# A change to a kernel

A Trainium2 kernel in raw Bass. Each change is traced through the code before it is run; then its result is given, and at the end why.

## The inputs

From the reference program:

~~~python
kernel_name = 'mk_early_fusion_d1_tok_img768_r4_0e612b'
~~~

The reference program's inputs, by name, type and shape:

~~~text
x: float32 [32, 3, 224, 224]
txt: float32 [32, 77, 192]
L0_tok_W: float32 [192, 3, 16, 16]
L0_tok_b: float32 [192]
L0_attn_dw_w: float32 [192, 1, 9]
L0_attn_pw_w: float32 [12, 16, 16]
L0_attn_pw_b: float32 [192]
L0_attn_ak_w: float32 [12, 9, 16]
L0_attn_ak_b: float32 [108]
L0_attn_pt_w: float32 [192, 192]
L0_attn_pt_b: float32 [192]
L0_ffn_Wg: float32 [192, 8]
L0_ffn_W1: float32 [8, 192, 1024]
L0_ffn_W2: float32 [8, 512, 192]
~~~

## The kernel

This version passes the check below. Parts that the changes do not touch are left out, as marked.

~~~python
import numpy as np
import concourse.bass as bass
from concourse import mybir
from contextlib import ExitStack
B, CIN, IMG, PATCH = 32, 3, 224, 16
GRID = IMG // PATCH
CURVE = 16
TI, TT, D = CURVE * CURVE, 77, 192
L = TI + TT
KC = CIN * PATCH * PATCH // 128
H, IPG, K = 12, 16, 9
PAD = (K - 1) // 2
D2 = D - 128
HA = 128 // IPG
HB = H - HA
E, TOPK, HID = 8, 2, 512
CAP = int(1.2 * B * L / E)
SLOT_TILE, CHUNK = 640, 128
# ... lines 19 to 27 left out
CT = [128, 128, TT]
ROW = 2 * D + H * K
SEG, R = 16, 21
LROWS = SEG * R + 2 * PAD
GIMG = 128 // SEG
NG = B // GIMG
RL = L - (SEG - 1) * R
SL = 7
NSL = R // SL
BIG = 1e30
NIT = NG + 1
# ... lines 39 to 45 stand in the diff
    rows = nc.dram_tensor("token_rows", (B, LROWS, ROW), fp32, kind="Internal").ap()
    xslots = nc.dram_tensor("expert_inputs", (NS, XW), u16, kind="Internal").ap()
    def wait(eng, sem, value):
        if isinstance(value, int) and value <= 0:
            return
        eng.wait_ge(sem, value)
# ... lines 52 to 54 left out
    with top:
# ... lines 56 to 59 left out
        sb, _, sem = allocator(top)
# ... lines 61 to 63 left out
        with st:
            sb, pb, sem = allocator(st)
            idn = sb("identity", [128, 128])
# ... lines 67 to 84 left out
            mv = sb("mean_var", [128, 6, 2])
            rs = sb("rstd", [128, 2, 6])
            tmp6 = sb("tmp6", [128, 2, 6])
# ... lines 88 to 95 stand in the diff
            kmax = sb("kmax", [128, R * H])
            ksum = sb("ksum", [128, R * H])
            krec = sb("krec", [128, R * H])
            prod = [sb(f"prod{n}", [128, SL * D]) for n in range(2)]
            xrow = sb("slot_rows", [128, R, XW], u16)
            xrow16 = xrow[:, :, :].bitcast(fp16)
            stats2 = sb("stats2", [128, R, 6])
# ... lines 103 to 111 stand in the diff
            lg, lg2, eq = sb("lg", [128, R, E]), sb("lg2", [128, R, E]), sb("eq", [128, R, E])
            m12, i12 = sb("m12", [128, TOPK, R]), sb("i12", [128, TOPK, R])
            oh = sb("onehot", [128, TOPK * E, R])
            ohv = sb("onehot_valid", [128, TOPK * E, R])
# ... lines 116 to 123 left out
            bankT = [pb(f"bankT{c}") for c in range(2)]
            bankK = [pb(f"bankK{c}") for c in range(2)]
            bankV = pb("bankV")
            bankN = pb("bankN")
# ... lines 128 to 130 left out
            fill_done = sem("fill_done")
            x_loaded = [sem(f"x_loaded{u}") for u in range(2)]
            txt_loaded = [sem(f"txt_loaded{u}") for u in range(2)]
            row_stored = [sem(f"row_stored{u}") for u in range(2)]
            conv_w_ready = sem("conv_w_ready")
            h_ready = sem("h_ready")
# ... lines 137 to 140 left out
            pool_step2 = sem("pool_step2")
# ... lines 142 to 145 left out
            key_ready = sem("key_ready")
            ca_done = sem("ca_done")
            v_ready = sem("v_ready")
# ... lines 149 to 161 stand in the diff
            h_stored = sem("h_stored")
            block = st.enter_context(nc.Block())
# ... lines 164 to 175 stand in the diff
                return isinstance(it, int) and it == n
            def turns_of(eng, body, peel):
                for it in range(peel):
# ... lines 179 to 182 left out
            def last_pair(it, q):
                return first(it, NG - 1) and q == PPI - 1
            @block.sync
            def _(sp):
                def load_x(j, u):
                    sp.dma_start(xb[u][:, :, :], x[bass.ds(4 * j + 2 * u, 2), :, :].rearrange("b p f -> p b f"))\
                      .then_inc(x_loaded[u], 16)
                def load_txt(j, u):
                    wait(sp, row_stored[u], 64 * j)
# ... lines 192 to 194 left out
                def store(j, u):
                    p = 2 * j + u
                    sp.wait_ge(v_evac, 3 * p + 3)
                    sp.wait_ge(kern_evac, 3 * p + 3)
                    for m in range(2):
                        img = rows[bass.ds(2 * p + m, 1), :, :]
                        sp.dma_start(img[:, PAD:PAD + TI, :].rearrange("b (c p) f -> p (b c) f", p=128),
# ... lines 202 to 237 stand in the diff
                load_x(0, 1)
# ... lines 239 to 266 stand in the diff
                    nc.gpsimd.memset(cst[:, k, :], c).then_inc(cst_set, 1)
                pool.wait_ge(zeroed, 1)
                for v in range(2):
                    nc.gpsimd.iota(empty[v][:, :, :].bitcast(i32)[:, :, META // 2:META // 2 + 1],
# ... lines 271 to 273 left out
                def layer_norm(mean, var, tmp, res, n, sem_, at):
                    TTn = nc.gpsimd.tensor_tensor
                    TTn(tmp[:, 0, :], var, cst[:, 1, 0:n], ALU.add).then_inc(sem_, 1)
                    pool.wait_ge(sem_, at + 1)
                    TTn(res[:, 0, :], tmp[:, 0, :], cst[:, 0, 0:n], ALU.pow).then_inc(sem_, 1)
                    pool.wait_ge(sem_, at + 2)
                    TTn(tmp[:, 1, :], mean, res[:, 0, :], ALU.mult).then_inc(sem_, 1)
                    pool.wait_ge(sem_, at + 3)
                    TTn(res[:, 1, :], tmp[:, 1, :], cst[:, 2, 0:n], ALU.mult).then_inc(sem_, 1)
                def pair_norm(p):
# ... lines 284 to 300 stand in the diff
                        nc.gpsimd.indirect_dma_start(
                            out=xslots[:, :], out_offset=bass.IndirectOffsetOnAxis(ap=idx[:, k, r:r + 1], axis=0),
                            in_=xrow[:, r, :], in_offset=None, bounds_check=NS - 1, oob_is_err=False)\
                            .then_inc(scattered, 16)
                    if part == 2:
                        pool.wait_ge(scattered, 16 * NSC * (g + 1))
# ... lines 307 to 319 stand in the diff
                    body(it)
                body(NG - 1)
                body(NIT - 1)
# ... lines 323 to 325 left out
            def _(act):
                act.wait_ge(zeroed, 1)
                act.dma_start(rows[:, 0:PAD, :], zeros[0:B, :].unsqueeze(1).to_broadcast([B, PAD, ROW]))\
                   .then_inc(fill_done, 16)
                tail = LROWS - PAD - L
                act.dma_start(rows[:, PAD + L:LROWS, :], zeros[0:B, :].unsqueeze(1).to_broadcast([B, tail, ROW]))\
                   .then_inc(fill_done, 16)
                act.dma_start(out[N:N + 2 * SLOT_TILE, :].rearrange("(p j) d -> p j d", p=CHUNK),
                              zeros[0:CHUNK, 0:D].unsqueeze(1).to_broadcast([CHUNK, 2 * SLOT_TILE // CHUNK, D]))\
                   .then_inc(fill_done, 16)
                act.wait_ge(empty_set, 2)
                tiles = xslots.rearrange("(e t p j) f -> e p t (j f)", t=TPE, p=CHUNK, e=E)
                for e in range(E):
                    for v in range(2):
                        act.dma_start(tiles[e][:, v::2, :], empty[v][:, :, :].rearrange("p j f -> p (j f)").unsqueeze(1)
                                      .to_broadcast([CHUNK, (TPE + 1 - v) // 2, SLOT_TILE // CHUNK * XW]))\
                           .then_inc(fill_done, 16)
                def normalise(p, u):
                    act.wait_ge(pool_step, NPOOL * (p + 1))
                    wait(act, tq_ready, 3 * p - 3)
                    for c in (0, 1, 2):
                        for m in range(2):
                            parts = [(0, 0, D)] if m == 0 else [(2 * 128, 0, 128), (D, 128, D2)]
                            for to, ch, n in parts:
                                last = nc.scalar.activation(
                                    qn[u][:, c, to:to + n], rowb[u][:, c, m, D + ch:D + ch + n], ACT.Identity,
                                    bias=rs[:, 1, 2 * c + m:2 * c + m + 1], scale=rs[:, 0, 2 * c + m:2 * c + m + 1])
                    last.then_inc(qn_ready, 1)
                def tiles_out(p, u):
                    for t in range(3):
                        act.wait_ge(tq_ready, 3 * p + t + 1)
                        if t == 0:
                            wait(act, ca_done, 3 * p - 3)
                        nc.scalar.copy(qT[u][:, t, PAD:PAD + L], bankT[(u + t) % 2][:, 0:L]).then_inc(qT_done, 1)
                def scores_out(p, j, u):
                    for c in range(3):
                        act.wait_ge(kern_ready, 3 * p + c + 1)
                        if c == 0:
                            wait(act, row_stored[u], 64 * j)
                        T = CT[c]
                        nc.scalar.copy(rowb[u][0:T, c, :, 2 * D:2 * D + HA * K],
                                       bankN[0:T, 0:2 * HA * K].rearrange("p (m k) -> p m k", m=2))
# ... lines 368 to 394 stand in the diff
                        if q == 3 and groups:
# ... lines 396 to 408 stand in the diff
                    body(it)
                body(NG - 1)
                body(NIT - 1)
            @block.vector
            def _(dve):
# ... lines 414 to 422 left out
                V.memset(zeros[:, :], 0.0).then_inc(zeroed, 1)
                dve.wait_ge(const_loaded, NCONST)
                V.tensor_copy(idn16[:, :], idn[:, :])
                for t in range(2):
                    for k in range(K):
                        last = V.tensor_scalar(conv_w[:, t, k, :], pw_sb[:, t, :], dw_sb[:, t, k:k + 1], None, ALU.mult)
                last.then_inc(conv_w_ready, 1)
                def norm(p, j, u):
                    wait(dve, row_stored[u], 64 * j)
                    for c in range(2):
                        dve.wait_ge(h_ready, 2 * p + c + 1)
# ... lines 434 to 439 left out
                    for c in (2, 0, 1):
                        for m in range(2):
                            last = V.bn_stats(stats[:, 2 * c + m, :], rowb[u][:, c, m, D:2 * D])
                    last.then_inc(stats_done, 1)
                    dve.wait_ge(stats_done, p + 1)
                    wait(dve, pool_step, NPOOL * p)
                    settled(dve)
                    for n in range(6):
                        last = V.bn_aggr(mv[:, n, :], stats[:, n, :])
                    last.then_inc(aggr_done, 1)
                def attend(p, u, t):
                    dve.wait_ge(key_ready, 3 * p + t + 1)
                    wait(dve, kern_ready, 3 * p - 3)
# ... lines 453 to 455 left out
                    T = CT[t]
# ... lines 457 to 466 left out
                    return counted[0]
                def after(g, k):
# ... lines 469 to 475 stand in the diff
                    a = done(V.tensor_reduce(kmax[:, :], kb[:, :, :], AX.X, ALU.max))
                    after(g, a)
                    V.tensor_tensor(kb[:, :, :], kb[:, :, :], kmax[:, :].unsqueeze(2).to_broadcast([128, R * H, K]),
                                    ALU.subtract).then_inc(sc_ready, 1)
                def softmax_end(g):
                    dve.wait_ge(sc_exp, g + 1)
                    a = done(V.tensor_reduce(ksum[:, :], kb[:, :, :], AX.X, ALU.add))
                    after(g, a)
                    a = done(V.reciprocal(krec[:, :], ksum[:, :]))
                    after(g, a)
                    a = done(V.tensor_tensor(kb[:, :, :], kb[:, :, :],
                                             krec[:, :].unsqueeze(2).to_broadcast([128, R * H, K]), ALU.mult))
                    after(g, a)
                def window(g, s):
                    acc = hg[:, SL * s:SL * (s + 1), :].rearrange("p a d -> p (a d)")
                    made, added = {}, {}
                    def mult(k):
                        if k >= 2:
                            after(g, added[k - 2])
                        made[k] = done(V.tensor_tensor(
                            prod[k % 2][:, :].rearrange("p (a d) -> p a d", d=IPG),
                            vx[:, (SL * s + k) * D:(SL * s + k + SL) * D].rearrange("p (a d) -> p a d", d=IPG),
                            kb[:, SL * s * H:SL * (s + 1) * H, k:k + 1].to_broadcast([128, SL * H, IPG]), ALU.mult))
                    def add(k):
# ... lines 500 to 520 stand in the diff
                    dve.wait_ge(lg_ready, g + 1)
                    a = done(V.tensor_copy(lg[:, :, :], bankN[:, 0:R * E].rearrange("p (r e) -> p r e", e=E)))
                    revv = rev[:, :].rearrange("p (r e) -> p r e", e=E)
# ... lines 524 to 545 left out
                    V.tensor_tensor(gap[:, :], m12[:, 1, :], m12[:, 0, :], ALU.subtract).then_inc(gap_ready, 1)
# ... lines 547 to 553 left out
                def places(g):
# ... lines 555 to 566 left out
                    dve.sem_inc(pre_read, 1)
# ... lines 568 to 588 left out
                    wait(dve, rows_sent, g)
# ... lines 590 to 594 left out
                    a = done(V.tensor_scalar(tid[:, :], tid[:, :], float(GIMG * L), None, ALU.add))
                norm(0, 0, 0)
# ... lines 597 to 621 stand in the diff
                    body(it)
                with dve.Fori(2, NIT - 2) as it:
# ... lines 624 to 627 left out
            def _(pe):
                T_ = nc.tensor
                def patch(p, j, u):
                    pe.wait_ge(x_loaded[u], 16 * (j + 1))
                    for c in range(2):
                        wait(pe, h_in_rows, 2 * p + c - 1)
                        for m in range(2):
                            for kc in range(KC):
                                mm = T_.matmul(bankH[c][:, m * D:(m + 1) * D],
                                               xb[u][:, m, kc * TI + c * 128:kc * TI + c * 128 + 128],
                                               wp_sb[:, kc, :], start=(kc == 0), stop=(kc == KC - 1))
                        mm.then_inc(h_ready, 1)
                def transposes(p, u):
                    pe.wait_ge(qn_ready, p + 1)
                    for t in range(3):
                        wait(pe, qT_done, 3 * p + t - 1)
                        for c in range(3):
                            T = CT[c]
                            mm = T_.transpose(bankT[(u + t) % 2][:, c * 128:c * 128 + T],
                                              qn[u][0:T, c, TILE_AT[t]:TILE_AT[t] + 128], idn[0:T, 0:T])
                        mm.then_inc(tq_ready, 1)
                def conv(p, u, t):
                    pe.wait_ge(qT_done, 3 * p + t + 1)
                    wait(pe, ca_done, 3 * p + t - 1)
                    for k in range(K):
                        mm = T_.matmul(bankK[(u + t) % 2][:, 0:L], conv_w[:, t // 2, k, :],
                                       qT[u][:, t, k:k + L], start=(k == 0), stop=(k == K - 1))
                    mm.then_inc(key_ready, 1)
                def values(p, u, c):
                    pe.wait_ge(qT_done, 3 * p + 3)
                    wait(pe, v_evac, 3 * p + c)
                    T, lo = CT[c], PAD + 128 * c
                    T_.matmul(bankV[0:T, 0:D], qT[u][:, 0, lo:lo + T], ptA_sb[:, :], start=True, stop=False)
                    T_.matmul(bankV[0:T, D:2 * D], qT[u][:, 1, lo:lo + T], ptA_sb[:, :], start=False, stop=False)
                    T_.matmul(bankV[0:T, 0:2 * D], qT[u][:, 2, lo:lo + T], ptB_sb[:, :], start=False, stop=True)\
                      .then_inc(v_ready, 1)
                def scores(p, u, c):
                    pe.wait_ge(ca_done, 3 * p + 3)
                    wait(pe, kern_evac, 3 * p + c)
                    T, n = CT[c], HA * K
                    for t in range(3):
                        mm = T_.matmul(bankN[0:T, t * n:(t + 1) * n], ca[u][:, t, 128 * c:128 * c + T],
# ... lines 670 to 696 stand in the diff
                    pe.wait_ge(v_evac, 3 * p + c)
                    T_.matmul(bankV[:, 0:16], low_sb[:, :], cnt[:, :], start=True, stop=True)
                    T_.matmul(bankV[:, 16:32], ones[:, 0:128], cnt[:, :], start=True, stop=True).then_inc(pre_ready, 1)
# ... lines 700 to 705 stand in the diff
                        logits(it - 1, 2 * NPAIR // 2 - 1)
                        counts_before(it - 1, NPAIR, 0)
# ... lines 708 to 728 stand in the diff
                for it in range(2):
                    body(it)
                with pe.Fori(2, NIT - 2) as it:
# ... lines 732 to 735 left out
        with st:
            sb, pb, sem = allocator(st)
            NJ, NCH = HID // 128, SLOT_TILE // CHUNK
# ... lines 739 to 743 left out
            NMETA = 5
# ... lines 745 to 781 left out
            def _(sp):
                def load_w(e):
                    for dst, src in ((wstage[:, 0:F1], W1[bass.ds(e, 1), 0:128, :].rearrange("e p f -> p (e f)")),
# ... lines 785 to 788 left out
                        sp.dma_start(dst, src).then_inc(w_loaded, 16)
                def body(i):
                    for t in range(BODY):
                        n, ee = BODY * i + t, t // TPE
                        wait(sp, xt_ready, n - 1)
                        wait(sp, meta_done, n - 1)
                        sp.dma_start(xin[t % 2][:, :, :], xslots[bass.ds(n * SLOT_TILE, SLOT_TILE), :]
                                     .rearrange("(p j) f -> p j f", j=NCH)).then_inc(xin_loaded[t % 2], 16)
                        if t % TPE == 1 and not (is_last(i) and ee == 1):
                            e = 2 * i + ee + 1
                            wait(sp, w_high, e)
                            wait(sp, w_low, e)
# ... lines 801 to 804 left out
            def _(pool):
                def body(i):
                    for t in range(BODY):
                        n, v = BODY * i + t, t % 2
                        pool.wait_ge(y_evac, NG2 * (n + 1))
                        if t % TPE == 0:
                            for v2 in range(2):
                                wait(pool, added[v2], adds(v2, i, t))
# ... lines 813 to 821 left out
            def _(act):
# ... lines 823 to 859 left out
            def _(dve):
# ... lines 861 to 881 left out
                def body(i):
                    for t in range(BODY):
# ... lines 884 to 889 left out
                        for lo, hi, k in parts:
                            last = V.tensor_scalar(wsl[t % NMETA][lo:hi, :],
# ... lines 892 to 921 left out
            def _(pe):
                T_ = nc.tensor
                def tr(i, t):
# ... lines 925 to 928 left out
                    for c in range(NCH):
                        for at, ch in ((0, 0), (SLOT_TILE, 128), (2 * SLOT_TILE, LOA)):
                            b, col = divmod(at + c * CHUNK, BX)
                            mm = T_.transpose(bankX[b][:, col:col + CHUNK], xin[v][:, c, ch:ch + 128].bitcast(fp16),
                                              idn16[:, :])
                    mm.then_inc(xt_ready, 1)
                def up(i, t):
# ... lines 936 to 941 left out
                    for j in range(NJ):
                        for m in range(2):
                            high, both, low = (xT[v][:, q * SLOT_TILE + m * HALF:q * SLOT_TILE + (m + 1) * HALF] for q in range(3))
                            for half, bank, ready, free in ((1, bankG, gate_ready, silu_done), (0, bankU, up_ready, prod_done)):
                                wait(pe, free, NU * n + 2 * j + m - 1)
                                lo = half * HID + j * 128
# ... lines 948 to 954 left out
                def down(i, t):
                    n, v, ee = BODY * i + t, t % 2, t // TPE
                    pe.wait_ge(lo_done, NJ * n + NJ)
                    for b in range(NG2):
                        wait(pe, y_evac, NG2 * n + b - 1)
                        for c in range(2 * b, min(2 * b + 2, NCH)):
                            cs = slice(c * CHUNK, (c + 1) * CHUNK)
                            o = bankY[(NG2 * t + b) % 2][:, (c % 2) * D:(c % 2 + 1) * D]
                            for j in range(NJ):
# ... lines 964 to 966 left out
                                mm = T_.matmul(o, hl[v][:, j, cs], wh[ee][:, ws], start=False, stop=(j == NJ - 1))
                        mm.then_inc(y_ready, 1)
# ... lines 969 to 994 left out
def _layout(a):
# ... lines 996 to 1013 left out
    ptt = np.asarray(a["L0_attn_pt_w"]).T
    ptBl = np.zeros((128, 2 * D), f)
    ptBl[:D2, :D] = ptt[128:]
# ... lines 1017 to 1022 stand in the diff
    slotbase = np.broadcast_to(np.array([e * CAPE + k * CAPK - 1 for k in range(TOPK) for e in range(E)]), (128, 16))
# ... lines 1024 to 1030 stand in the diff
    }
def kernel(**inputs):
    import concourse.bacc as _bacc
# ... lines 1034 to 1044 left out
~~~

## The check

Each version is built for the chip and then run in the instruction-level simulator with its race detector on. The run must end, and the outputs must be finite and agree with the reference within bounds. A version can fail by a data race, a semaphore race, a deadlock, NaN or inf, wrong values, a read of memory that it has not written, or a refusal by the build. The simulator fills memory that was never written with NaN and refuses most reads of bytes that still belong to an earlier tile.

## Change 1, to the kernel above

~~~diff
--- before.py
+++ after.py
@@ -39,7 +39,7 @@
 LOB, LOA, META = D, D + D2, 2 * D
 XW = META + 8
 WSCALE = 64.0
-def build(nc, x, txt, wpatch, tokb, dw, pw, pwb, akA, akB, akb, ptA, ptB, ptb, wg, W1, W2,
+def build(nc, x, txt, wpatch, tokb, dw, pw, pwb, akA, akB, akb, ptA, ptB, ptb, wg, wgpair, W1, W2,
           ident, lower, revrank, valid, slotbase, tokid, out):
     fp32, fp16, i32, u16 = mybir.dt.float32, mybir.dt.float16, mybir.dt.int32, mybir.dt.uint16
     ALU, ACT, AX = mybir.AluOpType, mybir.ActivationFunctionType, mybir.AxisListType
@@ -88,8 +88,7 @@
             cst = sb("pool_constants", [128, 3, R])
             zeros = sb("zeros", [128, ROW])
             empty = [sb(f"empty_slots{v}", [CHUNK, SLOT_TILE // CHUNK, XW], u16) for v in range(2)]
-            vx = sb("values_or_normed", [128, (R + 2 * PAD) * D])
-            xn = vx[:, 0:R * D].rearrange("p (r d) -> p r d", d=D)
+            vx = sb("window_values", [128, (R + 2 * PAD) * D])
             kb = sb("kb", [128, R * H, K])
             hg = sb("hidden_group", [128, R, D])
             akb_sb = sb("akb_sb", [128, H * K])
@@ -103,9 +102,8 @@
             mv2 = sb("mean_var2", [128, R, 2])
             rs2 = sb("rstd2", [128, 2, R])
             tmp21 = sb("tmp21", [128, 2, R])
-            xTa = [sb(f"xTa{n}", [128, 3 * 128]) for n in range(2)]
-            xTb = [sb(f"xTb{n}", [D2, 3 * 128]) for n in range(2)]
-            wgA, wgB = sb("wgA", [128, E]), sb("wgB", [D2, E])
+            xTr = [sb(f"xTr{n}", [128, 3 * 128]) for n in range(2)]
+            wgA, wgP, wgC = sb("wgA", [128, E]), sb("wgP", [128, 2 * E]), sb("wgC", [128, E])
             low_sb, ones = sb("lower_sb", [128, 128]), sb("ones", [128, TOPK * E * R])
             rev, val, tid = sb("rev", [128, R * E]), sb("val", [128, R]), sb("token_numbers", [128, R])
             sbase = sb("sbase", [128, TOPK * E])
@@ -149,13 +147,15 @@
             v_evac = sem("v_evac")
             kern_ready = sem("kern_ready")
             kern_evac = sem("kern_evac")
-            g_loaded = sem("g_loaded")
+            vk_loaded = sem("vk_loaded")
+            hg_loaded = sem("hg_loaded")
             step = sem("vector_step")
             sc_ready, sc_exp = sem("sc_ready"), sem("sc_exp")
             window_done = sem("window_done")
             aggr2_done = sem("aggr2_done")
             xn_ready, xh_ready, xl_ready = sem("xn_ready"), sem("xh_ready"), sem("xl_ready")
             tr_ready, tr_evac, lg_ready, lg_read = sem("tr_ready"), sem("tr_evac"), sem("lg_ready"), sem("lg_read")
+            routed = sem("routed")
             gap_ready, ex_ready = sem("gap_ready"), sem("ex_ready")
             cnt_ready, pre_ready, pre_read = sem("cnt_ready"), sem("pre_ready"), sem("pre_read")
             idx_ready, scattered, rows_sent = sem("idx_ready"), sem("scattered"), sem("rows_sent")
@@ -164,12 +164,14 @@
             CONSTS = [(idn[:, :], ident), (wp_sb[:, :, :], wpatch), (tokb_sb[:, :], tokb), (dw_sb[:, :, :], dw),
                       (pw_sb[:, :, :], pw), (pwb_sb[:, :], pwb), (akA_sb[:, :], akA), (akB_sb[:, :], akB),
                       (ptA_sb[:, :], ptA), (ptB_sb[:, :], ptB), (ptb_sb[:, :], ptb),
-                      (akb_sb[:, :], akb), (wgA[:, :], wg[0:128, :]), (wgB[:, :], wg[128:D, :]), (low_sb[:, :], lower),
+                      (akb_sb[:, :], akb), (wgA[:, :], wg[0:128, :]), (wgP[:, :], wgpair), (wgC[:, :], wg[D2:D, :]), (low_sb[:, :], lower),
                       (rev[:, :], revrank), (val[:, :], valid), (sbase[:, :], slotbase), (tid[:, :], tokid)]
             NCONST = 16 * len(CONSTS)
             NFILL = 3 + 2 * E
             NPOOL = 4
-            NQ = R // 3
+            PAIRS = [min(2 * n, R - 2) for n in range(-(-R // 2))]
+            NQ = len(PAIRS)
+            GI3 = 2 * (GIMG // 2 - 1)
             NSC = TOPK * R
             PPI = GIMG // 2
             def first(it, n=0):
@@ -202,36 +204,42 @@
                                      rowb[u][:, 0:2, m, :]).then_inc(row_stored[u], 16)
                         sp.dma_start(img[:, PAD + TI:PAD + L, :].rearrange("b p f -> p (b f)"),
                                      rowb[u][0:TT, 2, m, :]).then_inc(row_stored[u], 16)
-                def load_group(g):
-                    for u in range(2):
-                        sp.wait_ge(row_stored[u], 64 * (2 * g + 2))
-                    wait(sp, tr_ready, NQ * g)
-                    wait(sp, xh_ready, g)
-                    wait(sp, xl_ready, g)
-                    wait(sp, h_stored, 16 * 2 * GIMG * g)
-                    for m in range(GIMG):
+                def load_vk(g, lo, hi):
+                    sp.wait_ge(row_stored[0], 64 * (2 * g + 2 if hi > 4 else 2 * g + 1))
+                    sp.wait_ge(row_stored[1], 64 * (2 * g + 2 if hi > 6 else 2 * g + 1))
+                    wait(sp, window_done, NSL * g)
+                    for m in range(lo, hi):
                         seg = rows[bass.ds(g * GIMG + m, 1), :, :]
                         ps = slice(m * SEG, (m + 1) * SEG)
                         body = seg[:, PAD:PAD + SEG * R, :].rearrange("b (s r) f -> (b s) r f", r=R)
+                        sp.dma_start(kb[ps, :, :].rearrange("p (r h) k -> p r (h k)", h=H),
+                                     body[:, :, 2 * D:ROW]).then_inc(vk_loaded, 16)
                         sp.dma_start(vx[ps, 0:R * D].rearrange("p (r d) -> p r d", d=D),
                                      seg[:, 0:SEG * R, 0:D].rearrange("b (s r) f -> (b s) r f", r=R))\
-                          .then_inc(g_loaded, 16)
+                          .then_inc(vk_loaded, 16)
                         sp.dma_start(vx[ps, R * D:(R + 2 * PAD) * D].rearrange("p (r d) -> p r d", d=D),
                                      seg[:, 2 * PAD:2 * PAD + SEG * R, 0:D]
                                      .rearrange("b (s r) f -> (b s) r f", r=R)[:, R - 2 * PAD:R, :])\
-                          .then_inc(g_loaded, 16)
-                        sp.dma_start(hg[ps, :, :], body[:, :, D:2 * D]).then_inc(g_loaded, 16)
-                        sp.dma_start(kb[ps, :, :].rearrange("p (r h) k -> p r (h k)", h=H),
-                                     body[:, :, 2 * D:ROW]).then_inc(g_loaded, 16)
-                def store_group(g):
-                    sp.wait_ge(window_done, g + 1)
+                          .then_inc(vk_loaded, 16)
+                def load_hidden(g):
+                    wait(sp, tr_ready, NQ * g)
+                    wait(sp, xh_ready, NSL * g)
+                    wait(sp, xl_ready, NSL * g)
+                    for m in range(GIMG):
+                        seg = rows[bass.ds(g * GIMG + m, 1), :, :]
+                        sp.dma_start(hg[m * SEG:(m + 1) * SEG, :, :],
+                                     seg[:, PAD:PAD + SEG * R, D:2 * D].rearrange("b (s r) f -> (b s) r f", r=R))\
+                          .then_inc(hg_loaded, 16)
+                def store_slice(g, s):
+                    sp.wait_ge(window_done, NSL * g + s + 1)
                     full = (SEG - 1) * R
                     for m in range(GIMG):
                         dst = out[bass.ds((g * GIMG + m) * L, L), :]
-                        sp.dma_start(dst[0:full, :].rearrange("(s r) d -> s r d", r=R),
-                                     hg[m * SEG:(m + 1) * SEG - 1, :, :]).then_inc(h_stored, 16)
-                        sp.dma_start(dst[full:L, :].rearrange("(s r) d -> s r d", r=RL),
-                                     hg[(m + 1) * SEG - 1:(m + 1) * SEG, 0:RL, :]).then_inc(h_stored, 16)
+                        sp.dma_start(dst[0:full, :].rearrange("(s r) d -> s r d", r=R)[:, s * SL:(s + 1) * SL, :],
+                                     hg[m * SEG:(m + 1) * SEG - 1, s * SL:(s + 1) * SL, :]).then_inc(h_stored, 16)
+                        n = min((s + 1) * SL, RL) - s * SL
+                        sp.dma_start(dst[full + s * SL:full + s * SL + n, :].unsqueeze(0),
+                                     hg[(m + 1) * SEG - 1:(m + 1) * SEG, s * SL:s * SL + n, :]).then_inc(h_stored, 16)
                 load_x(0, 0)
                 for dst, src in CONSTS:
                     sp.dma_start(dst, src).then_inc(const_loaded, 16)
@@ -239,28 +247,39 @@
                 sp.wait_ge(zeroed, 1)
                 for u in range(2):
                     load_txt(0, u)
+                sp.wait_ge(h_ready, 2)
+                load_x(1, 0)
                 def body(it):
-                    if not first(it):
-                        if first(it, 1):
-                            sp.wait_ge(fill_done, 16 * NFILL)
-                        load_group(it - 1)
+                    pairs, groups = not first(it, NIT - 1), not first(it)
                     for q in range(PPI):
-                        if not first(it, NIT - 1):
+                        if pairs:
                             j, u = 2 * it + q // 2, q % 2
+                            if not (first(it, NG - 1) and q >= 1):
+                                sp.wait_ge(h_ready, 2 * (PPI * it + q + 1) + 2)
+                                load_x(j + 1 + u, 1 - u)
+                            if q == 3:
+                                if first(it):
+                                    sp.wait_ge(fill_done, 16 * NFILL)
+                                load_vk(it, 0, GI3)
+                        if groups and q == 1:
+                            store_slice(it - 1, 0)
+                        if pairs:
                             store(j, u)
                             if not (first(it, NG - 1) and q >= 2):
-                                sp.wait_ge(h_ready, 2 * (2 * j + u) + 2)
-                                load_x(j + 1, u)
                                 load_txt(j + 1, u)
-                        if q == 2 and not first(it):
-                            store_group(it - 1)
+                        if groups and q == 1:
+                            store_slice(it - 1, 1)
+                        if groups and q == 2:
+                            store_slice(it - 1, 2)
+                    if pairs:
+                        load_vk(it, GI3, GIMG)
+                        load_hidden(it)
                 for it in range(2):
                     body(it)
                 with sp.Fori(2, NIT - 2) as it:
                     body(it)
                 body(NG - 1)
                 body(NIT - 1)
-                sp.wait_ge(h_stored, 16 * 2 * B)
             @block.gpsimd
             def _(pool):
                 for k, c in enumerate((-0.5, EPS, -1.0)):
@@ -284,17 +303,21 @@
                     pool.wait_ge(aggr_done, p + 1)
                     wait(pool, qn_ready, p)
                     layer_norm(mv[:, :, 0], mv[:, :, 1], tmp6, rs, 6, pool_step, NPOOL * p)
-                def group_norm(g):
-                    pool.wait_ge(aggr2_done, g + 1)
-                    layer_norm(mv2[:, :, 0], mv2[:, :, 1], tmp21, rs2, R, pool_step2, NPOOL * g)
-                    pool.wait_ge(xh_ready, g + 1)
-                    nc.gpsimd.tensor_tensor(xrow16[:, :, LOB:LOA], xn[:, :, 128:D], xrow16[:, :, 128:D], ALU.subtract)
-                    nc.gpsimd.tensor_tensor(xrow16[:, :, LOA:META], xn[:, :, 0:128], xrow16[:, :, 0:128], ALU.subtract)\
+                def group_norm(g, s):
+                    ss = slice(s * SL, (s + 1) * SL)
+                    pool.wait_ge(aggr2_done, NSL * g + s + 1)
+                    layer_norm(mv2[:, ss, 0], mv2[:, ss, 1], tmp21[:, :, ss], rs2[:, :, ss], SL, pool_step2,
+                               NPOOL * (NSL * g + s))
+                def low_parts(g, s):
+                    ss = slice(s * SL, (s + 1) * SL)
+                    pool.wait_ge(xh_ready, NSL * g + s + 1)
+                    nc.gpsimd.tensor_tensor(xrow16[:, ss, LOB:LOA], hg[:, ss, 128:D], xrow16[:, ss, 128:D], ALU.subtract)
+                    nc.gpsimd.tensor_tensor(xrow16[:, ss, LOA:META], hg[:, ss, 0:128], xrow16[:, ss, 0:128], ALU.subtract)\
                         .then_inc(xl_ready, 1)
                 def scatter(g, part):
                     if part == 0:
                         pool.wait_ge(idx_ready, g + 1)
-                        pool.wait_ge(xl_ready, g + 1)
+                        pool.wait_ge(xl_ready, NSL * g + NSL)
                         settled(pool)
                     for n in range(part * NSC // 3, (part + 1) * NSC // 3):
                         k, r = n // R, n % R
@@ -307,13 +330,24 @@
                         pool.sem_inc(rows_sent, 1)
                 pair_norm(0)
                 def body(it):
+                    older = not first(it) and not first(it, 1)
                     for q in range(PPI):
+                        g = it - 1
+                        if older and q < 2:
+                            scatter(it - 2, 2 * q)
+                        if q == 1 and not first(it):
+                            group_norm(g, 0)
                         if not first(it, NIT - 1) and not last_pair(it, q):
                             pair_norm(PPI * it + q + 1)
-                        if q < 3 and not first(it) and not first(it, 1):
-                            scatter(it - 2, q)
+                        if older and q == 0:
+                            scatter(it - 2, 1)
+                        if q == 1 and not first(it):
+                            group_norm(g, 1)
+                            low_parts(g, 0)
                         if q == 2 and not first(it):
-                            group_norm(it - 1)
+                            low_parts(g, 1)
+                            group_norm(g, 2)
+                            low_parts(g, 2)
                 for it in range(2):
                     body(it)
                 with pool.Fori(2, NIT - 2) as it:
@@ -368,27 +402,33 @@
                         nc.scalar.copy(rowb[u][0:T, c, :, 2 * D + HA * K:ROW],
                                        bankN[0:T, 2 * HA * K:2 * H * K].rearrange("p (m k) -> p m k", m=2))\
                           .then_inc(kern_evac, 1)
-                def normalise_group(g):
-                    act.wait_ge(pool_step2, NPOOL * (g + 1))
-                    for r in range(R):
-                        last = nc.scalar.activation(xn[:, r, :], hg[:, r, :], ACT.Identity,
+                def normalise_slice(g, s):
+                    act.wait_ge(pool_step2, NPOOL * (NSL * g + s + 1))
+                    act.wait_ge(h_stored, 16 * 2 * GIMG * (NSL * g + s + 1))
+                    for r in range(s * SL, (s + 1) * SL):
+                        last = nc.scalar.activation(hg[:, r, :], hg[:, r, :], ACT.Identity,
                                                     bias=rs2[:, 1, r:r + 1], scale=rs2[:, 0, r:r + 1])
                     last.then_inc(xn_ready, 1)
-                    act.wait_ge(xn_ready, g + 1)
-                    wait(act, rows_sent, g)
-                    nc.scalar.copy(xrow16[:, :, 0:D], xn[:, :, :]).then_inc(xh_ready, 1)
+                    act.wait_ge(xn_ready, NSL * g + s + 1)
+                    if s == 0:
+                        wait(act, rows_sent, g)
+                    ss = slice(s * SL, (s + 1) * SL)
+                    nc.scalar.copy(xrow16[:, ss, 0:D], hg[:, ss, :]).then_inc(xh_ready, 1)
                 def routing_out(g):
                     for n in range(NQ):
                         act.wait_ge(tr_ready, NQ * g + n + 1)
-                        wait(act, lg_ready, g)
-                        nc.scalar.copy(xTa[n % 2][:, :], bankT[0][:, 0:384])
-                        nc.scalar.copy(xTb[n % 2][:, :], bankT[1][0:D2, 0:384]).then_inc(tr_evac, 1)
+                        if n == 0:
+                            wait(act, lg_ready, g)
+                        if n > 1:
+                            act.wait_ge(routed, NQ * g + n - 1)
+                        nc.scalar.copy(xTr[n % 2][:, :], bankT[n % 2][:, 0:384]).then_inc(tr_evac, 1)
                 def body(it):
+                    pairs, groups = not first(it, NIT - 1), not first(it)
                     for q in range(PPI):
                         p, j, u = PPI * it + q, 2 * it + q // 2, q % 2
-                        pairs, groups = not first(it, NIT - 1), not first(it)
-                        if pairs:
-                            tiles_out(p, u)
+                        more = pairs and not last_pair(it, q)
+                        if more:
+                            normalise(p + 1, 1 - u)
                         if q == 0 and groups:
                             act.wait_ge(sc_ready, it)
                             nc.scalar.activation(kb[:, :, :], kb[:, :, :], ACT.Exp).then_inc(sc_exp, 1)
@@ -396,13 +436,17 @@
                             routing_out(it - 1)
                             act.wait_ge(gap_ready, it)
                             nc.scalar.activation(ex[:, :], gap[:, :], ACT.Exp).then_inc(ex_ready, 1)
+                        if more:
+                            tiles_out(p + 1, 1 - u)
                         if pairs:
                             scores_out(p, j, u)
-                            if not last_pair(it, q):
-                                normalise(p + 1, (u + 1) % 2)
-                        if q == 2 and groups:
-                            normalise_group(it - 1)
+                        if groups and q == 1:
+                            normalise_slice(it - 1, 0)
+                            normalise_slice(it - 1, 1)
+                        if groups and q == 2:
+                            normalise_slice(it - 1, 2)
                 normalise(0, 0)
+                tiles_out(0, 0)
                 for it in range(2):
                     body(it)
                 with act.Fori(2, NIT - 2) as it:
@@ -469,7 +513,7 @@
                     dve.wait_ge(step, g * per_group[0] + k if per_group else k)
                 def softmax_top(g):
                     counted[0] = 0
-                    dve.wait_ge(g_loaded, 16 * 4 * GIMG * (g + 1))
+                    dve.wait_ge(vk_loaded, 16 * 3 * GIMG * (g + 1))
                     kbf = kb[:, :, :].rearrange("p (r h) k -> p r (h k)", h=H)
                     a = done(V.tensor_tensor(kbf, kbf, akb_sb[:, :].unsqueeze(1).to_broadcast([128, R, H * K]), ALU.add))
                     after(g, a)
@@ -500,21 +544,27 @@
                         after(g, max(made[k], added.get(k - 1, 0)))
                         added[k] = done(V.tensor_tensor(acc, acc, prod[k % 2][:, :], ALU.add))
                     mult(0)
+                    yield
                     for k in range(1, K):
                         mult(k)
+                        yield
+                        if s == 0 and k == 1:
+                            dve.wait_ge(hg_loaded, 16 * GIMG * (g + 1))
                         add(k - 1)
+                        yield
                     add(K - 1)
                     after(g, added[K - 1])
-                def group_stats(g):
+                    yield
+                def slice_stats(g, s):
                     settled(dve)
-                    for r in range(R):
+                    for r in range(s * SL, (s + 1) * SL):
                         ins = V.bn_stats(stats2[:, r, :], hg[:, r, :])
-                        if r == 0:
+                        if r == s * SL:
                             ins.then_inc(window_done, 1)
                     a = done(ins)
                     after(g, a)
                     settled(dve)
-                    for r in range(R):
+                    for r in range(s * SL, (s + 1) * SL):
                         ins = V.bn_aggr(mv2[:, r, :], stats2[:, r, :])
                     ins.then_inc(aggr2_done, 1)
                 def top_two(g):
@@ -597,25 +647,31 @@
                 def body(it):
                     pairs, groups = not first(it, NIT - 1), not first(it)
                     g = it - 1
+                    sums = [window(g, s) for s in range(NSL)]
+                    def part(s, n):
+                        for _ in range(n):
+                            next(sums[s])
+                    beside = {
+                        (0, 1): lambda: softmax_top(g),
+                        (0, 2): lambda: (softmax_end(g), part(0, 6)),
+                        (0, 3): lambda: part(0, 12),
+                        (1, 0): lambda: (slice_stats(g, 0), part(1, 6)),
+                        (1, 1): lambda: part(1, 6),
+                        (1, 2): lambda: (part(1, 6), slice_stats(g, 1)),
+                        (1, 3): lambda: part(2, 9),
+                        (2, 0): lambda: part(2, 5),
+                        (2, 1): lambda: (part(2, 4), slice_stats(g, 2)),
+                        (3, 2): lambda: (top_two(g), places(g)),
+                    } if groups else {}
                     for q in range(PPI):
                         p, j, u = PPI * it + q, 2 * it + q // 2, q % 2
-                        if pairs and not last_pair(it, q):
-                            norm(p + 1, j + u, (u + 1) % 2)
-                        if q == 0 and groups:
-                            softmax_top(g)
-                        if q == 3 and groups:
-                            top_two(g)
-                        for t in range(3):
-                            if q == 3 and t == 2 and groups:
-                                places(g)
-                            if pairs:
+                        for t in range(4):
+                            if (q, t) in beside:
+                                beside[q, t]()
+                            if t == 0 and pairs and not last_pair(it, q):
+                                norm(p + 1, j + u, 1 - u)
+                            if t < 3 and pairs:
                                 attend(p, u, t)
-                        if q < 3 and groups:
-                            if q == 0:
-                                softmax_end(g)
-                            window(g, q)
-                            if q == 2:
-                                group_stats(g)
                     if groups and not per_group:
                         per_group.append(counted[0])
                 for it in range(2):
@@ -670,27 +726,29 @@
                                        (akB_sb if t == 2 else akA_sb)[:, :], start=True, stop=True)
                     mm.then_inc(kern_ready, 1)
                 def logits(g, p):
-                    pe.wait_ge(xn_ready, g + 1)
                     pe.wait_ge(qT_done, 3 * p + 3)
                     pe.wait_ge(kern_evac, 3 * p)
-                    for n in range(NQ):
-                        if n:
-                            pe.wait_ge(tr_evac, NQ * g + n)
-                        for j in range(3):
-                            r = 3 * n + j
-                            T_.transpose(bankT[0][:, j * 128:(j + 1) * 128], xn[:, r, 0:128], idn[:, :])
-                            mm = T_.transpose(bankT[1][0:D2, j * 128:(j + 1) * 128], xn[:, r, 128:D], idn[:, :])
+                    for n, r in enumerate(PAIRS):
+                        pe.wait_ge(xn_ready, NSL * g + (r + 1) // SL + 1)
+                        if n > 1:
+                            pe.wait_ge(tr_evac, NQ * g + n - 1)
+                        for i in range(3):
+                            mm = T_.transpose(bankT[n % 2][:, i * 128:(i + 1) * 128],
+                                              hg[:, r:r + 2, :].rearrange("p r d -> p (r d)")[:, i * 128:(i + 1) * 128],
+                                              idn[:, :])
                         mm.then_inc(tr_ready, 1)
                         if n:
-                            route(n - 1)
-                    pe.wait_ge(tr_evac, NQ * g + NQ)
-                    route(NQ - 1).then_inc(lg_ready, 1)
-                def route(n):
-                    for j in range(3):
-                        r = 3 * n + j
-                        o = bankN[:, r * E:(r + 1) * E]
-                        T_.matmul(o, xTa[n % 2][:, j * 128:(j + 1) * 128], wgA[:, :], start=True, stop=False)
-                        mm = T_.matmul(o, xTb[n % 2][:, j * 128:(j + 1) * 128], wgB[:, :], start=False, stop=True)
+                            route(g, n - 1)
+                    route(g, NQ - 1).then_inc(lg_ready, 1)
+                def route(g, n):
+                    r = PAIRS[n]
+                    pe.wait_ge(tr_evac, NQ * g + n + 1)
+                    for i, w in ((0, wgA), (1, wgC)):
+                        T_.matmul(bankN[:, (r + i) * E:(r + i + 1) * E], xTr[n % 2][:, i * 256:i * 256 + 128], w[:, :],
+                                  start=True, stop=False)
+                    mm = T_.matmul(bankN[:, r * E:(r + 2) * E], xTr[n % 2][:, 128:256], wgP[:, :], start=False, stop=True)
+                    if n < NQ - 1:
+                        mm.then_inc(routed, 1)
                     return mm
                 def counts_before(g, p, c):
                     pe.wait_ge(cnt_ready, g + 1)
@@ -700,6 +758,7 @@
                 pe.wait_ge(const_loaded, NCONST)
                 pe.wait_ge(zeroed, 1)
                 patch(0, 0, 0)
+                transposes(0, 0)
                 def body(it):
                     pairs, groups = not first(it, NIT - 1), not first(it)
                     if not pairs:
@@ -708,21 +767,25 @@
                         return
                     for q in range(PPI):
                         p, j, u = PPI * it + q, 2 * it + q // 2, q % 2
+                        routing = q == 3 and groups
                         if not last_pair(it, q):
-                            patch(p + 1, j + u, (u + 1) % 2)
-                        transposes(p, u)
+                            patch(p + 1, j + u, 1 - u)
                         if first(it) and q == 0:
                             pe.wait_ge(conv_w_ready, 1)
-                        if q == 3 and groups:
+                        conv(p, u, 0)
+                        values(p, u, 0)
+                        conv(p, u, 1)
+                        values(p, u, 1)
+                        if routing:
                             logits(it - 1, p)
-                        for t in range(3):
-                            if q == 3 and t == 2 and groups:
-                                counts_before(it - 1, p, 2)
-                            conv(p, u, t)
-                            if q == 3 and t == 2 and groups:
-                                pe.wait_ge(pre_read, it)
-                            values(p, u, t)
-                        if q == 3 and groups:
+                        conv(p, u, 2)
+                        if routing:
+                            counts_before(it - 1, p, 2)
+                            pe.wait_ge(pre_read, it)
+                        values(p, u, 2)
+                        if not last_pair(it, q):
+                            transposes(p + 1, 1 - u)
+                        if routing:
                             pe.wait_ge(lg_read, it)
                         for c in range(3):
                             scores(p, u, c)
@@ -1017,6 +1080,10 @@
     ptBl[D2:, D:] = ptt[128:]
     def rep(v, n=1):
         return np.broadcast_to(np.tile(np.asarray(v), n), (128, n * len(v)))
+    wgate = np.asarray(a["L0_ffn_Wg"])
+    wgpair = np.zeros((128, 2 * E), f)
+    wgpair[:D2, :E] = wgate[128:]
+    wgpair[D2:, E:] = wgate[:D2]
     revrank = np.broadcast_to(np.tile(E - np.arange(E), R), (128, R * E)).astype(f)
     valid = np.array([[(p % SEG) * R + r < L for r in range(R)] for p in range(128)]).astype(f)
     tokid = np.array([[(p // SEG) * L + (p % SEG) * R + r for r in range(R)] for p in range(128)]).astype(f)
@@ -1024,7 +1091,7 @@
     return {
         "x": xs, "txt": np.asarray(a["txt"]), "wpatch": wt, "tokb": rep(a["L0_tok_b"], 2), "dw": dwl, "pw": pwl,
         "pwb": pwbl, "akA": akl[0], "akB": akl[1], "akb": rep(a["L0_attn_ak_b"]), "ptA": ptt[:128], "ptB": ptBl,
-        "ptb": rep(a["L0_attn_pt_b"], 2), "wg": np.asarray(a["L0_ffn_Wg"]), "W1": np.asarray(a["L0_ffn_W1"]),
+        "ptb": rep(a["L0_attn_pt_b"], 2), "wg": wgate, "wgpair": wgpair, "W1": np.asarray(a["L0_ffn_W1"]),
         "W2": np.asarray(a["L0_ffn_W2"]), "ident": np.eye(128, dtype=f),
         "lower": np.triu(np.ones((128, 128), f), 1), "revrank": revrank, "valid": valid,
         "slotbase": slotbase.astype(f), "tokid": tokid,
~~~

### Trace

1. The diff in order.
   - `build` and `_layout` add `wgpair` [128, 2E].
   - The view `xn` of `vx` goes, so normalised rows live in `hg`.
   - `xTa/xTb` become `xTr[2]` [128,384]. `wgB` becomes `wgP`, `wgC`.
   - Semaphores: `g_loaded` splits into `vk_loaded`, `hg_loaded`; `routed` is new.
   - `NQ` goes from 7 to `len(PAIRS)`; `GI3` is new.
   - SP: `load_vk`, `load_hidden`, `store_slice`, and the order of x loads.
   - Pool: `group_norm` and `low_parts` run per slice.
   - ACT: `normalise_slice` in place in `hg`; `routing_out` uses `bankT[n % 2]`; `tiles_out` moves a pair ahead.
   - DVE: `window` becomes a generator; `slice_stats` is per slice, with the table `beside`.
   - PE: `logits`, `route` (bankT, bankN), and `transposes` a pair ahead.

2. Constants. `GIMG`=8, `NG`=4, `NIT`=5, `NSL`=3, `PPI`=4. `PAIRS` = 0,2,...,18,19, so `NQ`=11. `GI3`=6. Group g is processed in body it=g+1: it=1 gives g=0, it=2 (the Fori trip) g=1, it=3 g=2, it=4 g=3.

3. Are the weights right for the three 128-wide blocks of a row pair? Block 0 is row r, channels 0:128 (`wgA`). Block 1 is row r 128:192 then row r+1 0:64; `wgpair[:D2, :E] = wgate[128:]` and `wgpair[D2:, E:] = wgate[:D2]` match. Block 2 is row r+1 64:192 (`wg[D2:D, :]`). All three are loaded through `CONSTS`, counted by `len(CONSTS)`. Operand shapes are [128,128] against [128,8] or [128,16]. This closes.

4. Do the x loads deadlock? At pair p SP waits `h_ready` 2(p+1)+2, which is patch(p+1). PE issues that at the top of q, needing `h_in_rows` from norm(p), already issued by DVE. `load_x(j + 1 + u, 1 - u)` fills the buffer patch(p+1) has just read, for pair p+3. The last is p=12 at it=3, q=0, matching the guard `q >= 1`. Closed.

5. Are rows in DRAM before `load_vk(it, 0, 6)` at q=3? Images 0..5 are pairs 0,1,2: `row_stored[0]` needs 64(2g+2), `row_stored[1]` 64(2g+1), which the conditionals give. Padding is covered by `fill_done` at it=0. Overwriting `kb`/`vx` waits for `window_done` 3g; the third increment for group g-1 comes at (2,1) of this body, after `after(g, added[K - 1])`. Closed.

6. Do the generator counts fit? A window yields 1+16+1=18 times. Slice 0: 6+12. Slice 1: 6+6+6. Slice 2: 9+5+4. All are 18, and each `slice_stats` follows its last part. Slices run one after another on `prod`, and the last add is waited for. Closed.

7. Does moving `transposes(p+1)` and `tiles_out(p+1)` ahead form a cycle? ACT runs normalise(p+1), tiles_out(p+1), scores_out(p). PE runs conv/values(p), transposes(p+1), scores(p). transposes(p+1) needs `qn_ready` p+2 from normalise(p+1), whose inputs are DVE norm(p+1) at t=0 and Pool pair_norm(p+1). No printed wait points back to scores(p). For `bankT`, count 3p+t-1 in `transposes` frees the same bank used two tiles earlier. Closed.

8. In-place `hg`: the ACT overwrite waits `h_stored` 256(3g+s+1). Slice s+1 stores raise the same semaphore, and SP does not wait for slice s to land first. The Trainium skill's DMA page says completion is not FIFO per issuing engine, and two DMAs sharing a semaphore can fill each other's count. So the value 256 for slice 0 could in principle be met by slice 1 increments. In time, slice 0 is stored before `store(j, u)`, which waits `kern_evac` of the same pair, so slice 1's stores come much later. It remains a possible fault, not a certain one.

9. Pool/ACT slice handshakes. At q=1 Pool does group_norm(0), pair_norm, group_norm(1), low_parts(0); ACT's slices 0,1 need only those norms and `rows_sent` g, produced by scatter part 2 at the top of q=1. At q=2, group_norm(2) precedes the wait for slice 2's xh. No cycle.

10. Accumulation in `route`. `T_.matmul(bankN[:, (r + i) * E:...], ..., start=True, stop=False)` runs for i=0, then i=1, then `bankN[:, r*E:(r+2)*E]` with `start=False`. As the PSUM page of the Trainium skill states, a start clears the bits of the whole 2 KiB bank in the written quadrants. The i=1 start clears the bits of row r's 8 columns. The third matmul then overwrites row r and adds only on row r+1. Row r's logits lose channels 0:128. `values` avoids this with `start=False` on its second matmul. On a chip, values from g=0 onward are finite and wrong.

11. Semaphore `routed`. The increment is `if n < NQ - 1: mm.then_inc(routed, 1)`, hence n=0..9: 10 per group. The last matmul raises `lg_ready` instead. The wait is `if n > 1: act.wait_ge(routed, NQ * g + n - 1)`, a stride of 11. Does the drift matter?
   - g=0: n=2 waits 1 (route 0); n=10 waits 9. It passes, ending at 10.
   - g=1: n=2 waits 12 = 10+2, so route(1). PE has issued transposes n=2, then route(1), which needs `tr_evac` 13; ACT has made 11+2=13. It passes. n=10 waits 20, route(9), which passes with `tr_evac` 21 from n=9. The total is 20.
   - g=2: n=2 waits 22+1=23. Before it, `routed` is 20; route(0) makes 21, route(1) makes 22. Route(2) would make 23.

12. Can route(2) run for g=2? In `logits` at n=3 PE waits `tr_evac` 22+2=24, met by ACT n=0,1. It transposes, then calls `route(g, 2)`, whose first line waits `tr_evac` 22+2+1=25. The 25th increment is on ACT's copy for n=2, which sits behind the wait for 23. ACT waits for PE and PE for ACT. Nothing else raises `routed` or `tr_evac` in the printed lines. The cycle closes in body it=3.

13. The `bankT` reuse in `logits` is sound: n>1 waits `tr_evac` 11g+n-1, the evacuation of n-2, and the last `route` waits 11g+11 before `transposes(p+1)`.

14. Ranking. Once the run gets there, the `routed` deadlock at g=2 is certain on every schedule and stops the run before outputs are compared. On a chip, the bit clearing of step 10 would give wrong values if the run ended. The shared `h_stored` count is only possible, though it would be reached earlier, at g=0. The forecast is a hang in the third group's routing, ACT waiting `routed`>=23 and PE waiting `tr_evac`>=25.

Verdict before the run: it deadlocks (chance of passing: 2 in 100).

### Result

The version failed with a semaphore race.

~~~text
SemaphoreRace: SP (I-194) increments semaphore 151:h_stored from 256 to 272 and is not ordered after Activation (I-1622)'s wait for it >= 256, which can be met by SP (I-169) (incremented it to 16), SP (I-170) (incremented it to 32), SP (I-171) (incremented it to 48), SP (I-172) (incremented it to 64), SP (I-173) (incremented it to 80), SP (I-174) (incremented it to 96), SP (I-175) (incremented it to 112), SP (I-176) (incremented it to 128), SP (I-177) (incremented it to 144), SP (I-178) (incremented it to 160), SP (I-179) (incremented it to 176), SP (I-180) (incremented it to 192), SP (I-181) (incremented it to 208), SP (I-182) (incremented it to 224), SP (I-183) (incremented it to 240), SP (I-184) (incremented it to 256) and also by SP (I-170) (incremented it to 32), SP (I-171) (incremented it to 48), SP (I-172) (incremented it to 64), SP (I-173) (incremented it to 80), SP (I-174) (incr
~~~

## Trying a fix

Step 8 found it: SP I-169 to I-184 are slice 0's 16 stores, reaching 256; I-194 belongs to a later slice, unordered with Activation I-1622's wait. The message is cut. `store_slice` must first wait for earlier slices. Steps 10, 11 and 12's faults are mended too.

~~~diff
--- before.py
+++ after.py
@@ -233,4 +233,5 @@
                 def store_slice(g, s):
                     sp.wait_ge(window_done, NSL * g + s + 1)
+                    wait(sp, h_stored, 16 * 2 * GIMG * (NSL * g + s))
                     full = (SEG - 1) * R
                     for m in range(GIMG):
@@ -421,5 +422,5 @@
                             wait(act, lg_ready, g)
                         if n > 1:
-                            act.wait_ge(routed, NQ * g + n - 1)
+                            act.wait_ge(routed, (NQ - 1) * g + n - 1)
                         nc.scalar.copy(xTr[n % 2][:, :], bankT[n % 2][:, 0:384]).then_inc(tr_evac, 1)
                 def body(it):
@@ -746,5 +747,5 @@
                     for i, w in ((0, wgA), (1, wgC)):
                         T_.matmul(bankN[:, (r + i) * E:(r + i + 1) * E], xTr[n % 2][:, i * 256:i * 256 + 128], w[:, :],
-                                  start=True, stop=False)
+                                  start=(i == 0), stop=False)
                     mm = T_.matmul(bankN[:, r * E:(r + 2) * E], xTr[n % 2][:, 128:256], wgP[:, :], start=False, stop=True)
                     if n < NQ - 1:
~~~

Each slice's stores are now issued after all earlier slices have landed, so every increment past Activation's threshold follows the ones it counts. SP waits only for its own stores, which need nothing further from another engine. `routed` gets its true stride of 10, and one start per row pair keeps both rows' partial sums, as in `values`. The remaining risk is a fault in left-out lines or a later race that the first stop hid. Chance of passing: 82 in 100.

The patched version passed the check.

The check passes, so the order added to `h_stored` is enough in the simulator; the patched version was not run on a chip. It is a cure. It gives up the overlap of one slice's stores with the next slice's, and SP issues nothing else during that wait. The edits to `routed` and `start` were not tested alone. Parts of the kernel are not printed, so for those lines only the simulator's pass speaks.

## Why change 1 failed

A shared count proves that a set of stores landed only if no later store can add to it first; an increment ordered after the wait, or after the counted ones, is safe. The DMA page of the Trainium skill warns of that filling. Before the change ACT wrote `xn`, not `hg`, and SP's `wait(sp, h_stored, 16 * 2 * GIMG * g)` preceded the next group's stores.

On a chip, ACT could overwrite `hg` while slice 0 is still being read, which would corrupt `out`. The page says that HWDGE writes 16 − k counts at once. The window work between the stores makes it rare; not run.

The trace in hindsight. Step 8 found the pair, then discounted it: "slice 1's stores come much later. It remains a possible fault, not a certain one." Elapsed time was taken for order. `store` waits `kern_evac` and `v_evac`, and `store_slice` waited only `window_done`; none of them waits for slice 0's count on `h_stored`. The race detector needs only a missing order. Step 14 admitted that this place is reached at g=0, yet ranked the hang at g=2 first. Step 9's "need only" leaves out ACT's wait on `h_stored`, though that wait closes no cycle.

The bit clearing of step 10 and the cycle of steps 11 and 12 hold on recount, but the run stopped before either fault could show. The patched version has `(NQ - 1) * g + n - 1`, which matches the 10 increments per group. It also has `start=(i == 0)`: row r's bits stay set, while row r+1's are clear, so the second matmul overwrites there and the third adds on both rows.

To carry over. When one batch of stores is split into slices that share a DMA semaphore, check that a later slice's increments are ordered after the consumer's wait or after the increments which that wait counts, or that each slice has its own semaphore. Here the issuing engine's wait for the earlier slices' full count gives that order. A gap in time between the slices is not an order.
